# Semaphore declarations and the GpSimd statements of the finish stage (attention scaling and the low half of the FFN activation)

A Trainium2 kernel in raw Bass, reviewed for correctness before it was run.

## The reference

~~~python
import numpy as np
import jax
import jax.numpy as jnp
def _softmax(x, axis=-1):
    return jax.nn.softmax(x, axis=axis)
def _gelu(x):
    return jax.nn.gelu(x, approximate=True)
def _silu(x):
    return jax.nn.silu(x)
def _sigmoid(x):
    return jax.nn.sigmoid(x)
def _layernorm(x, axis=-1, eps=1e-05):
    m = jnp.mean(x, axis=axis, keepdims=True)
    v = jnp.var(x, axis=axis, keepdims=True)
    return (x - m) / jnp.sqrt(v + eps)
def _scatter_add(tgt, idx, src, axis=0):
    return tgt.at[idx].add(src)
def _segment_sum(src, seg, n):
    return jax.ops.segment_sum(src, seg, n)
kernel_name = 'mk_seq_postln_d1_jaxref_r4_68da40'
def setup_inputs(seed: int=0):
    np.random.seed(seed)
    _w = jnp.asarray
    def _L0_attn_setup():
        import jax, jax.numpy as jnp
        from jax import lax
        import numpy as np
        import math
        EMBED_DIM = 256
        NUM_HEADS = 16
        REDUCTION = 2
        key = jax.random.key(seed)
        ks = jax.random.split(key, 11)
        B, N, C = (2, 1024, EMBED_DIM)
        s = 1.0 / math.sqrt(C)
        return {'x': jax.random.normal(ks[0], (B, N, C), jnp.float32), 'q_w': jax.random.normal(ks[1], (C, C), jnp.float32) * s, 'q_b': jax.random.normal(ks[2], (C,), jnp.float32) * s, 'k_w': jax.random.normal(ks[3], (C, C), jnp.float32) * s, 'k_b': jax.random.normal(ks[4], (C,), jnp.float32) * s, 'v_w': jax.random.normal(ks[5], (C, C), jnp.float32) * s, 'v_b': jax.random.normal(ks[6], (C,), jnp.float32) * s, 'conv_w': jax.random.normal(ks[7], (C, 1, 3), jnp.float32) * 0.5, 'conv_b': jax.random.normal(ks[8], (C,), jnp.float32) * 0.1, 'out_w': jax.random.normal(ks[9], (C, C), jnp.float32) * s, 'out_b': jax.random.normal(ks[10], (C,), jnp.float32) * s}
    _L0_attn_in = _L0_attn_setup()
    def _L0_ffn_setup():
        import jax, jax.numpy as jnp
        import numpy as np
        B, S, H, F, G = (8, 512, 256, 1024, 128)
        EPS = 1e-05
        def _dequant(q, scales, g):
            K, N = q.shape
            w = (q.astype(jnp.float32) - 128.0).reshape(K // g, g, N) * scales[:, None, :]
            return w.reshape(K, N)
        key = jax.random.key(seed)
        ks = jax.random.split(key, 8)
        x = jax.random.normal(ks[0], (B, S, H), dtype=jnp.float32)
        ln_gamma = jnp.ones((H,), jnp.float32)
        ln_beta = jnp.zeros((H,), jnp.float32)
        fc1_q = jax.random.randint(ks[1], (H, F), 0, 64, dtype=jnp.int32)
        fc2_q = jax.random.randint(ks[2], (F, H), 0, 64, dtype=jnp.int32)
        fc1_scales = jax.random.uniform(ks[3], (H // G, F), jnp.float32) * 0.02 + 0.001
        fc2_scales = jax.random.uniform(ks[4], (F // G, H), jnp.float32) * 0.02 + 0.001
        fc1_bias = jax.random.normal(ks[5], (F,), jnp.float32) * 0.02
        fc2_bias = jax.random.normal(ks[6], (H,), jnp.float32) * 0.02
        return {'x': x, 'ln_gamma': ln_gamma, 'ln_beta': ln_beta, 'fc1_q': fc1_q, 'fc1_scales': fc1_scales, 'fc1_bias': fc1_bias, 'fc2_q': fc2_q, 'fc2_scales': fc2_scales, 'fc2_bias': fc2_bias}
    _L0_ffn_in = _L0_ffn_setup()
    _d = {'L0_attn_x': _L0_attn_in['x'], 'L0_attn_q_w': _L0_attn_in['q_w'], 'L0_attn_q_b': _L0_attn_in['q_b'], 'L0_attn_k_w': _L0_attn_in['k_w'], 'L0_attn_k_b': _L0_attn_in['k_b'], 'L0_attn_v_w': _L0_attn_in['v_w'], 'L0_attn_v_b': _L0_attn_in['v_b'], 'L0_attn_conv_w': _L0_attn_in['conv_w'], 'L0_attn_conv_b': _L0_attn_in['conv_b'], 'L0_attn_out_w': _L0_attn_in['out_w'], 'L0_attn_out_b': _L0_attn_in['out_b'], 'L0_ffn_ln_gamma': _L0_ffn_in['ln_gamma'], 'L0_ffn_ln_beta': _L0_ffn_in['ln_beta'], 'L0_ffn_fc1_q': _L0_ffn_in['fc1_q'], 'L0_ffn_fc1_scales': _L0_ffn_in['fc1_scales'], 'L0_ffn_fc1_bias': _L0_ffn_in['fc1_bias'], 'L0_ffn_fc2_q': _L0_ffn_in['fc2_q'], 'L0_ffn_fc2_scales': _L0_ffn_in['fc2_scales'], 'L0_ffn_fc2_bias': _L0_ffn_in['fc2_bias']}
    _x0 = _d['L0_attn_x']
    _d['L0_attn_x'] = jax.random.normal(jax.random.fold_in(jax.random.key(seed), 1), (8, 2048, 256), dtype=_x0.dtype)
    del _x0
    return _d
def reference(L0_attn_x, L0_attn_q_w, L0_attn_q_b, L0_attn_k_w, L0_attn_k_b, L0_attn_v_w, L0_attn_v_b, L0_attn_conv_w, L0_attn_conv_b, L0_attn_out_w, L0_attn_out_b, L0_ffn_ln_gamma, L0_ffn_ln_beta, L0_ffn_fc1_q, L0_ffn_fc1_scales, L0_ffn_fc1_bias, L0_ffn_fc2_q, L0_ffn_fc2_scales, L0_ffn_fc2_bias):
    def _L0_attn_ref(x, q_w, q_b, k_w, k_b, v_w, v_b, conv_w, conv_b, out_w, out_b):
        import jax, jax.numpy as jnp
        from jax import lax
        import numpy as np
        import math
        EMBED_DIM = 256
        NUM_HEADS = 16
        REDUCTION = 2
        B, N, C = x.shape
        H = NUM_HEADS
        D = C // H
        scale = 1.0 / math.sqrt(D)
        q = x @ q_w.T + q_b
        xd = jnp.transpose(x, (0, 2, 1))
        xd = lax.conv_general_dilated(xd, conv_w, window_strides=(REDUCTION,), padding=[(1, 1)], feature_group_count=C, dimension_numbers=('NCH', 'OIH', 'NCH'))
        xd = xd + conv_b[None, :, None]
        xd = jnp.transpose(xd, (0, 2, 1))
        k = xd @ k_w.T + k_b
        v = xd @ v_w.T + v_b
        Nk = k.shape[1]
        q = q.reshape(B, N, H, D).transpose(0, 2, 1, 3)
        k = k.reshape(B, Nk, H, D).transpose(0, 2, 1, 3)
        v = v.reshape(B, Nk, H, D).transpose(0, 2, 1, 3)
        att = jnp.einsum('bhnd,bhmd->bhnm', q, k) * scale
        att = jax.nn.softmax(att, axis=-1)
        out = jnp.einsum('bhnm,bhmd->bhnd', att, v)
        out = out.transpose(0, 2, 1, 3).reshape(B, N, C)
        return out @ out_w.T + out_b
    def _L0_ffn_ref(x, ln_gamma, ln_beta, fc1_q, fc1_scales, fc1_bias, fc2_q, fc2_scales, fc2_bias):
        import jax, jax.numpy as jnp
        import numpy as np
        B, S, H, F, G = (8, 512, 256, 1024, 128)
        EPS = 1e-05
        def _dequant(q, scales, g):
            K, N = q.shape
            w = (q.astype(jnp.float32) - 128.0).reshape(K // g, g, N) * scales[:, None, :]
            return w.reshape(K, N)
        residual = x
        mu = jnp.mean(x, axis=-1, keepdims=True)
        var = jnp.mean(jnp.square(x - mu), axis=-1, keepdims=True)
        h = (x - mu) * jax.lax.rsqrt(var + EPS) * ln_gamma + ln_beta
        hf = h.reshape(-1, H)
        w1 = _dequant(fc1_q, fc1_scales, G)
        y = hf @ w1 + fc1_bias
        y = jax.nn.silu(y)
        w2 = _dequant(fc2_q, fc2_scales, G)
        z = y @ w2 + fc2_bias
        return residual + 0.5 * z.reshape(residual.shape)
    x = L0_attn_x
    x = _layernorm(x + _L0_attn_ref(x, L0_attn_q_w, L0_attn_q_b, L0_attn_k_w, L0_attn_k_b, L0_attn_v_w, L0_attn_v_b, L0_attn_conv_w, L0_attn_conv_b, L0_attn_out_w, L0_attn_out_b), axis=-1)
    x = _layernorm(x + _L0_ffn_ref(x, L0_ffn_ln_gamma, L0_ffn_ln_beta, L0_ffn_fc1_q, L0_ffn_fc1_scales, L0_ffn_fc1_bias, L0_ffn_fc2_q, L0_ffn_fc2_scales, L0_ffn_fc2_bias), axis=-1)
    return x
_drawn_inputs = setup_inputs
def setup_inputs(seed=0):
    import zlib
    import numpy as np
    out = dict(_drawn_inputs(seed))
    spreads = {'L0_ffn_ln_gamma': (1.0, 0.2), 'L0_ffn_ln_beta': (0.0, 0.1)}
    factors = {'L0_attn_q_b': 26.569,
     'L0_attn_k_b': 200.0,
     'L0_attn_v_b': 3.293,
     'L0_attn_conv_b': 2.745,
     'L0_attn_out_b': 2.714,
     'L0_ffn_fc1_bias': 63.989,
     'L0_ffn_fc2_bias': 200.0}
    for name, (base, spread) in spreads.items():
        noise = np.random.default_rng([zlib.crc32(name.encode()), seed]).standard_normal(out[name].shape)
        drawn = base * np.exp(spread * noise) if base else spread * noise
        out[name] = jnp.asarray(drawn.astype(out[name].dtype))
    for name, factor in factors.items():
        out[name] = (out[name] * factor).astype(out[name].dtype)
    return out
~~~

## The kernel before

This version passed the check below.

Parts that the change does not touch are left out, as marked.

~~~python
from contextlib import ExitStack
from concourse import mybir
F32 = mybir.dt.float32
F32R = mybir.dt.float32r
I32 = mybir.dt.int32
ALU = mybir.AluOpType
ACT = mybir.ActivationFunctionType
AX = mybir.AxisListType
P = 128
B, N, C = 8, 2048, 256
H, D = 16, 16
NK = N // 2
F = 1024
QB = 512
NB = B * N // QB
BPB = N // QB
CC = C // P
FC = F // P
TT = QB // P
KB = QB // 2
KT = NK // P
G = 4
HG = H // G
KMAX = 3 * D
VC = 2 * D
DEN = NB * H // P
STEPS = G * KT
LEAD = 12
EPS = 1e-5
QB_C, KB_C, VB_C, CB_C, GA_C, BE_C, CW_C, B1_C = 0, 2, 4, 6, 8, 10, 12, 18
NCOLS = B1_C + FC
OB_R, B2_R, S1_R, S2_R = 0, C, 2 * C, 2 * C + CC * F
NROWS = S2_R + FC * C
def build_layer(nc, x, wq_t, wk_t, wv_t, wo_t, w1_q, w2_q, cols, rows, out):
    x_blk = x.rearrange("(n t p) c -> n p t c", t=TT, p=P)
    out_blk = out.rearrange("(n t p) c -> n p t c", t=TT, p=P)
    scratch = lambda name, shape: nc.dram_tensor(name, shape, F32, kind="Internal").ap()
# ... lines 38 to 44 left out
    with ExitStack() as whole:
        keep = lambda name, shape, dt=F32: whole.enter_context(nc.sbuf_tensor(name, shape, dt))
# ... lines 47 to 56 left out
        with ExitStack() as until_finish:
            room = lambda name, shape, dt=F32: until_finish.enter_context(nc.sbuf_tensor(name, shape, dt))
# ... lines 59 to 62 left out
            q_loaded = [until_finish.enter_context(nc.semaphore(f"q_loaded{g}")) for g in range(G)]
            kv_loaded = [until_finish.enter_context(nc.semaphore(f"kv_loaded{g}")) for g in range(G)]
# ... lines 65 to 68 left out
def stage(nc):
    ctx = ExitStack()
    sb = lambda name, shape, dt=F32: ctx.enter_context(nc.sbuf_tensor(name, shape, dt))
    ps = lambda name, shape: ctx.enter_context(nc.psum_tensor(name, shape, F32))
    sem = lambda name: ctx.enter_context(nc.semaphore(name))
# ... lines 74 to 88 left out
def setup(nc, e):
# ... lines 90 to 92 left out
    with ctx:
# ... lines 94 to 106 left out
        FH = FC // 2
# ... lines 108 to 129 left out
        def _(pool):
# ... lines 131 to 143 left out
            for i, (full, hi, lo) in enumerate(pieces):
                pool.wait_ge(hi_up, i + 1)
                pool.tensor_tensor(lo, full, hi.bitcast(F32), ALU.subtract)
        @block.scalar
        def _(act):
# ... lines 149 to 169 left out
        def _(dve):
            dve.wait_ge(consts, 3)
            dve.wait_ge(small_loaded, 2 * 16)
            for c in range(CC):
                dve.tensor_scalar(vb_wide[:, c, :], ones[:, :], col[:, VB_C + c:VB_C + c + 1], None,
                                  ALU.mult).then_inc(vb_up, 1)
            dve.tensor_scalar(qb_scaled[:, :], col[:, QB_C:QB_C + CC], float(D) ** -0.5, None, ALU.mult)
            dve.wait_ge(w1_loaded, (1 + CC) * 16)
            for c in range(CC):
                dve.scalar_tensor_tensor(out=w1_f[:, c, :], in0=w1_int[:, c, :], scalar=-128.0, in1=w1_s[:, c, :],
                                         op0=ALU.add, op1=ALU.mult).then_inc(w1_up, 1)
            for c in range(CC):
                dve.wait_ge(w1_up, c + 1)
                dve.tensor_scalar(w1_g[:, c, :], w1_f[:, c, :], col[:, GA_C + c:GA_C + c + 1], None,
                                  ALU.mult).then_inc(full_up, 1)
            for c in range(CC):
                dve.wait_ge(full_up, c + 1)
                dve.tensor_copy(pieces[c][1], pieces[c][0]).then_inc(hi_up, 1)
            for i, k in enumerate((0, FH)):
                dve.wait_ge(scaled, i + 1)
                dve.scalar_tensor_tensor(out=w2_f[:, k:k + FH, :], in0=w2_int[:, k:k + FH, :], scalar=-128.0,
                                         in1=w2_s[:, k:k + FH, :], op0=ALU.add, op1=ALU.mult).then_inc(full_up, 1)
            for i in range(CC, CC + 2):
                dve.wait_ge(full_up, i + 1)
# ... lines 194 to 199 left out
            dve.wait_ge(filled, 1)
            dve.tensor_scalar(b1_half[:, :], b1[:, :], 0.5, None, ALU.mult)
def project(nc, e):
    x_blk, col, ident, wq, wk, wv, qb_scaled = (
# ... lines 204 to 206 left out
    with ctx:
# ... lines 208 to 229 left out
        ST = 5 * 16
# ... lines 231 to 346 left out
        def _(dve):
            def convolve(b, j):
# ... lines 349 to 358 left out
                for c in range(CC):
                    dve.tensor_scalar(acc[0][:, c, :], x_t[i][:, c, 0:QB:2], w(c, 0), col[:, CB_C + c:CB_C + c + 1],
                                      ALU.mult, ALU.add).then_inc(acc_up, 1)
                for c in range(CC):
                    dve.wait_ge(acc_up, 2 * CC * m + c + 1)
                    dve.scalar_tensor_tensor(out=acc[1][:, c, :], in0=x_t[i][:, c, 1:QB:2], scalar=w(c, 1),
                                             in1=acc[0][:, c, :], op0=ALU.mult, op1=ALU.add).then_inc(acc_up, 1)
                for c in range(CC):
                    dve.wait_ge(acc_up, 2 * CC * m + CC + c + 1)
                    dve.scalar_tensor_tensor(out=conv[i][:, c, :], in0=x_t[i][:, c, 2:QB + 1:2], scalar=w(c, 2),
                                             in1=acc[1][:, c, :], op0=ALU.mult, op1=ALU.add).then_inc(conv_up, 1)
            def upper_halves(b, j):
                m, i = BPB * b + j, j % 2
# ... lines 372 to 379 left out
        def _(pool):
            for i in two:
                pool.memset(v_f[i][:, :, :, :], 1.0).then_inc(ones_up, 1)
            with pool.Fori(0, B) as b:
                for j in range(BPB):
# ... lines 385 to 387 left out
                    pool.tensor_tensor(q_lo[i][:, :, :], q_f[i][:, :, :], q_hi[i][:, :, :].bitcast(F32),
                                       ALU.subtract).then_inc(lo_up, 1)
                    pool.wait_ge(hi_up, 2 * m + 2)
                    pool.tensor_tensor(k_lo[i][:, :, :], k_f[i][:, :, :], k_hi[i][:, :, :].bitcast(F32),
                                       ALU.subtract).then_inc(lo_up, 1)
def attention(nc, e):
    o_d, all_dens, all_rdens, ident, q_s, k_s, v_s, q_loaded, kv_loaded = (
        e[k] for k in ("o_d", "all_dens", "all_rdens", "ident", "q_s", "k_s", "v_s", "q_loaded", "kv_loaded"))
    ctx, sb, ps, sem = stage(nc)
    with ctx:
        two, groups = range(2), range(G)
        RING = 3
# ... lines 400 to 406 left out
        score_ps = [ps(f"score_ps{i}", [P, 2, QB]) for i in two]
        spare_ps = [ps(f"spare_ps{i}", [P, QB]) for i in range(RING)]
        pv_ps = ps("pv_ps", [P, QB])
        m_loaded = [sem(f"m_loaded{g}") for g in groups]
# ... lines 411 to 413 left out
        scored, exped, pv_done, o_up = (sem(n) for n in ("scored", "exped", "pv_done", "o_up"))
        den_loaded, rden_up, rden_stored = sem("early_den_loaded"), sem("early_rden_up"), sem("early_rden_stored")
        begun = sem("sp_begun2")
        QL, KVL, ML, OS = 6 * 16, 7 * 16, 16, 16
        half_rows = range(2)
        TURN = (2 * KT - LEAD) % KT
        def bank(s, u):
            return spare_ps[(4 * s + u + (s - TURN - 1 + KT) // KT) % RING]
        assert (4 * STEPS + G) % RING == 0
        block = ctx.enter_context(nc.Block())
        @block.sync
        def _(sp):
# ... lines 426 to 467 left out
            one_block(NB - 1, False, None)
            sp.wait_ge(rden_up, DEN - 1)
            for k in range(DEN - 1):
                sp.dma_start(all_rdens[k], rdens[k][:, :]).then_inc(rden_stored, 16)
# ... lines 472 to 475 left out
        def _(pe):
            def first(n, part, u):
                g, r = part // KT % G, part % KT
                n1 = n + part // STEPS
                if r == 0 and u == 0:
                    pe.wait_ge(q_loaded[g], QL * (n1 + 1))
                    if isinstance(n1, int) and n1 == 0:
                        pe.wait_ge(kv_loaded[g], KVL)
                t, a, h, keys = r // 2, r % 2, u % 2, u // 2
                s = part - LEAD
                if s % KT == TURN + 1 and u == RING - 1 and s > TURN - KT:
                    pe.wait_ge(row_up, 1 + G * n + (s - TURN - 1 + KT) // KT + 1)
                else:
                    near = s % KT == TURN + 1 and u < RING - 1
                    pe.wait_ge(first_used, 4 * (STEPS * n + part) + u + 1 + near)
                pe.matmul(bank(s, u)[:, :], q_s[g][0:P - 1, 2 * a + h, t * P:(t + 1) * P],
                          k_s[g][0:P - 1, a, keys * 512:(keys + 1) * 512], start=True, stop=True)\
                    .then_inc(first_mm, 1)
            def turn_max(n, s, more):
                g = (s - TURN) // KT + 1
                pe.wait_ge(maxed, G * n + g + 1)
                pe.wait_ge(first_used, 4 * STEPS * n + (4 * (s + LEAD) + 2 if more else 4 * STEPS) + RING)
                pe.transpose(bank(s, 4)[0:TT * HG, 0:P], neg_max[g % 2][:, :], ident[:, :]).then_inc(turned, 1)
            def scores(n, s, a):
                n, s = (n + 1, 0) if s == STEPS else (n, s)
                g, t = s // KT, s % KT
                if t == 0 and a == 0:
                    pe.wait_ge(m_loaded[g], 1 + ML * (n + 1))
                pe.wait_ge(exped, 2 * (STEPS * n + s) + a + 1)
                for h in half_rows:
                    last = pe.matmul(score_ps[a][:, h, :], k_s[g][:, a, t * P:(t + 1) * P],
                                     q_s[g][:, 2 * a + h, :], start=True, stop=True)
                last.then_inc(scored, 1)
            def weigh(n, s):
                g, t = s // KT, s % KT
                if t == 0:
                    pe.wait_ge(o_up, 1 + G * n + g)
                pe.wait_ge(exped, 2 * (STEPS * n + s) + 4)
                for h in range(HG):
                    last = pe.matmul(pv_ps[h * VC:(h + 1) * VC, :], v_s[g][:, t, h, :], probs[s % 2][:, h, :],
                                     start=t == 0, stop=t == KT - 1)
                last.then_inc(pv_done, 1)
            def one_block(n, more):
                for s in range(STEPS):
                    ahead = more or s + LEAD < STEPS
                    follow = more or s + 1 < STEPS
                    if ahead:
                        first(n, s + LEAD, 0)
                    if follow:
                        scores(n, s + 1, 0)
                    if ahead:
                        first(n, s + LEAD, 1)
                    if follow:
                        scores(n, s + 1, 1)
                    if ahead:
                        first(n, s + LEAD, 2)
                    weigh(n, s)
                    if ahead:
                        first(n, s + LEAD, 3)
                    if s % KT == TURN and (more or s + KT < STEPS):
                        turn_max(n, s, more or s + LEAD < STEPS)
            pe.sem_inc(first_used, RING)
            pe.sem_inc(exped, 2)
            for part in range(LEAD):
                for u in range(4):
                    first(0, part, u)
                if part - LEAD == TURN - KT:
                    turn_max(0, part - LEAD, True)
            scores(0, 0, 0)
            scores(0, 0, 1)
            with pe.Fori(0, NB - 1) as n:
                one_block(n, True)
            one_block(NB - 1, False)
        @block.scalar
        def _(act):
            def exps(n, s):
                n, s = (n + 1, 0) if s == STEPS else (n, s)
                k = STEPS * n + s
                for a in range(2):
                    if a == 0:
                        act.wait_ge(pv_done, k + 1)
                    act.wait_ge(scored, 2 * k + a + 1)
                    nc.scalar.activation(probs[s % 2][:, 2 * a:2 * a + 2, :], score_ps[a][:, :, :], ACT.Exp)\
                        .then_inc(exped, 1)
            def one_block(n, more):
                for s in range(STEPS):
                    if more or s + 1 < STEPS:
                        exps(n, s + 1)
                    if s % KT == KT - 1:
                        g = s // KT
                        act.wait_ge(o_stored[g % 2], 1 + OS * 2 * n + OS * (g // 2))
                        act.wait_ge(pv_done, STEPS * n + s + 1 + 2)
                        nc.scalar.activation(o_sb[g % 2][:, :], pv_ps[:, :], ACT.Copy).then_inc(o_up, 1)
            act.sem_inc(pv_done, 2)
            exps(0, 0)
            with act.Fori(0, NB - 1) as n:
                one_block(n, True)
            one_block(NB - 1, False)
        @block.vector
        def _(dve):
            def maxima(n, part):
                g, r = part // KT % G, part % KT
                t, a = r // 2, r % 2
                for u in range(4):
                    h, keys = u % 2, u // 2
                    i = 4 * (STEPS * n + part) + u
                    dve.wait_ge(first_mm, i + 1)
                    c = (2 * a + h) * TT + t
                    dve.reduce_max(half_max[g % 2][:, c, keys:keys + 1], bank(part - LEAD, u)[:, :], AX.X)\
                        .then_inc(first_used, 1)
                if r == KT - 1:
                    dve.wait_ge(first_used, 4 * (STEPS * n + part + 1) + RING)
                    dve.tensor_reduce(neg_max[g % 2][:, :], half_max[g % 2][:, :, :], AX.X, ALU.max, negate=True)\
                        .then_inc(maxed, 1)
            def rows(n, s):
                g = (s - TURN) // KT + 1
                n, g = (n + 1, 0) if g == G else (n, g)
                slot, full = (g - 2, n + 1) if g >= 2 else (g + 2, n)
                dve.wait_ge(m_loaded[slot], 1 + ML * full)
                dve.wait_ge(turned, G * n + g + 1)
                dve.tensor_copy(max_row[g % 2][:, :], bank(s, 4)[0:TT * HG, 0:P]).then_inc(row_up, 1)
            def one_block(n, more):
                for s in range(STEPS):
                    if more or s + LEAD < STEPS:
                        maxima(n, s + LEAD)
                    if s % KT == TURN and (more or s + KT < STEPS):
                        rows(n, s)
            for part in range(LEAD):
                maxima(0, part)
                if part - LEAD == TURN - KT:
                    rows(0, part - LEAD)
            with dve.Fori(0, NB - 1) as n:
                one_block(n, True)
            one_block(NB - 1, False)
            dve.wait_ge(den_loaded, 16 * (DEN - 1))
            for k in range(DEN - 1):
                dve.reciprocal(rdens[k][:, :], dens[k][:, :]).then_inc(rden_up, 1)
def finish(nc, e):
    x_blk, out_blk, o_d, rden_d, all_dens, all_rdens, ident, wo = (
        e[k] for k in ("x_blk", "out_blk", "o_d", "rden_d", "all_dens", "all_rdens", "ident", "wo"))
    w1_hi, w1_lo, w2_hi, w2_lo, b1, b1_half, ob, b2_half, minus_half = (
        e[k] for k in ("w1_hi", "w1_lo", "w2_hi", "w2_lo", "b1", "b1_half", "ob", "b2_half", "minus_half"))
    ctx, sb, ps, sem = stage(nc)
    with ctx:
        two = range(2)
        RING = 4
        UNROLL = 4
        x_in = [sb(f"x_res{i}", [P, TT, C]) for i in two]
        num = [sb(f"num{i}", [P, CC, QB]) for i in two]
        rden = [sb(f"rden{i}", [P, CC, QB]) for i in two]
        r1, x1, hid, r3 = (sb(name, [P, TT, C]) for name in ("r1", "x1", "hid", "r3"))
        x1_b2 = [sb(f"x1_b2_{i}", [P, TT, C]) for i in range(UNROLL)]
        h_hi, h_lo = sb("h_hi", [P, CC, QB], F32R), sb("h_lo", [P, CC, QB], F32R)
        tanh, y = [sb(f"tanh{i}", [P, QB]) for i in two], [sb(f"y{i}", [P, QB]) for i in two]
        act_f = [sb(f"act_f{i}", [P, QB]) for i in range(RING)]
        a_hi = [sb(f"a_hi{i}", [P, FC, QB], F32R) for i in two]
        a_lo = [sb(f"a_lo{i}", [P, FC, QB], F32R) for i in two]
        y_out = [sb(f"y_out{i}", [P, TT, C]) for i in two]
        dens, rdens = sb("last_dens", [P, QB]), sb("last_rdens", [P, QB])
        stats = [sb(f"stats{i}", [P, TT, 6]) for i in range(3)]
        mv = [sb(f"mv{i}", [P, TT, 2]) for i in range(3)]
        var_e = [sb(f"var_e{i}", [P, TT]) for i in range(3)]
        rstd = [sb(f"rstd{i}", [P, TT]) for i in range(3)]
        proj_ps = [ps(f"proj_ps{i}", [P, 2, C]) for i in two]
        ht_ps = [ps(f"ht_ps{c}", [P, QB]) for c in range(CC)]
        fc1_ps = [ps(f"fc1_ps{i}", [P, QB]) for i in two]
        fc2_ps = [ps(f"fc2_ps{i}", [P, 2, C]) for i in two]
        den_loaded, rden_stored = sem("den_loaded"), sem("rden_stored")
        in_loaded = [sem(f"in_loaded{i}") for i in two]
        out_stored = [sem(f"out_stored{i}") for i in two]
        rden_up, attn_up, xob_up, proj_mm, r1_up = (sem(n) for n in ("rden_up", "attn_up", "xob_up", "proj_mm", "r1_up"))
        st = [sem(f"st{i}") for i in range(3)]
        pw = [sem(f"pw{i}") for i in range(3)]
        x1_up, x1b_up, hid_up, ht_mm, hhi_up, hlo_up = (
            sem(n) for n in ("x1_up", "x1b_up", "hid_up", "ht_mm", "hhi_up", "hlo_up"))
        fc1_mm, pre_up, act_up, ahi_up, alo_up, fc2_mm, r3_up, y_up = (
            sem(n) for n in ("fc1_mm", "pre_up", "act_up", "ahi_up", "alo_up", "fc2_mm", "r3_up", "y_up"))
        sp_begun = sem("sp_begun3")
        LD = (1 + 2 * CC) * 16
        SN = 2 * TT + 1
        FIRST, LAST = -2, NB + 1
        TURNS = (NB - 4) // UNROLL
        block = ctx.enter_context(nc.Block())
        class Round:
            def __init__(self, i, k):
                self.i, self.k, self.n = i, k, UNROLL * i + 2 + k
            def has(self, d):
                return not isinstance(self.i, int) or 0 <= self.n + d < NB
            def buf(self, d, count=2):
                return (2 + self.k + d) % count
            def pair(self, d):
                return 2 * self.i + (2 + self.k + d) // 2
        def rounds(eng, body):
            for n in range(FIRST, 2):
                body(Round(0, n - 2))
            with eng.Fori(0, TURNS) as i:
                for k in range(UNROLL):
                    body(Round(i, k))
            for n in range(2 + UNROLL * TURNS, LAST + 1):
                body(Round(TURNS, n - 2 - UNROLL * TURNS))
        @block.sync
        def _(sp):
            def load(n, j):
                sp.dma_start(x_in[j][:, :, :], x_blk[n]).then_inc(in_loaded[j], 16)
                for c in range(CC):
                    heads = slice(c * P // D, (c + 1) * P // D)
                    sp.dma_start(num[j][:, c, :], o_d[n][heads, 0:D, :]).then_inc(in_loaded[j], 16)
                    each_row = rden_d[n][heads, :].unsqueeze(1).to_broadcast([P // D, D, QB])
                    sp.dma_start(rden[j][:, c, :], each_row).then_inc(in_loaded[j], 16)
            def body(r):
                n = r.n
                if r.has(0) and r.has(2):
                    sp.wait_ge(r1_up, 2 * n + 3)
                    sp.wait_ge(sp_begun, 1)
                    load(n + 2, r.buf(2))
                if r.has(-2):
                    sp.wait_ge(y_up, 1 + TT * n - TT)
                    sp.wait_ge(sp_begun, 1)
                    sp.dma_start(out_blk[n - 2], y_out[r.buf(-2)][:, :, :]).then_inc(out_stored[r.buf(-2)], 16)
            sp.sem_inc(sp_begun, 1)
            for given in (fc1_mm, ht_mm, *out_stored, hlo_up, r1_up, r3_up, x1b_up, y_up):
                sp.sem_inc(given, 1)
            sp.sem_inc(fc2_mm, 3)
            for j in two:
                load(j, j)
            sp.dma_start(dens[:, :], all_dens[DEN - 1]).then_inc(den_loaded, 16)
            sp.wait_ge(rden_up, 1)
            sp.dma_start(all_rdens[DEN - 1], rdens[:, :]).then_inc(rden_stored, 16)
            sp.wait_ge(rden_stored, 16)
            rounds(sp, body)
            for j in two:
                sp.wait_ge(out_stored[j], 1 + 16 * NB // 2)
        @block.tensor
        def _(pe):
            def project_out(n, j):
                pe.wait_ge(attn_up, n + 1)
                pe.wait_ge(r1_up, 1 + 2 * n)
                for t in range(TT):
                    for c in range(CC):
                        last = pe.matmul(proj_ps[t // 2][:, t % 2, :], num[j][:, c, t * P:(t + 1) * P], wo[:, c, :],
                                         start=c == 0, stop=c == CC - 1)
                    if t % 2:
                        last.then_inc(proj_mm, 1)
            def turn_hidden(n):
                pe.wait_ge(hid_up, TT * n + TT)
                pe.wait_ge(hlo_up, 1 + CC * n)
                for c in range(CC):
                    for t in range(TT):
                        last = pe.transpose(ht_ps[c][:, t * P:(t + 1) * P], hid[:, t, c * P:(c + 1) * P], ident[:, :])
                    last.then_inc(ht_mm, 1)
            def fc1(n, f):
                if f == 0:
                    pe.wait_ge(hlo_up, 1 + CC * n + CC)
                pe.wait_ge(pre_up, FC * 2 * n + 2 * f + 2)
                cut = slice(f * P, (f + 1) * P)
                pairs = [(w, h, c) for c in range(CC) for w, h in ((w1_hi, h_hi), (w1_lo, h_hi), (w1_hi, h_lo))]
                for i, (w, h, c) in enumerate(pairs):
                    last = pe.matmul(fc1_ps[f % 2][:, :], w[:, c, cut], h[:, c, :], start=i == 0,
                                     stop=i == len(pairs) - 1)
                last.then_inc(fc1_mm, 1)
            def fc2(n, j, part):
                if part == 0:
                    pe.wait_ge(alo_up, FC * n + FC + RING)
                    pe.wait_ge(r3_up, 1 + 2 * n)
                t, half = part // 2, part % 2
                cut = slice(t * P, (t + 1) * P)
                for f in range(half * FC // 2, (half + 1) * FC // 2):
                    for i, (a, w) in enumerate(((a_hi, w2_hi), (a_hi, w2_lo), (a_lo, w2_hi))):
                        last = pe.matmul(fc2_ps[t // 2][:, t % 2, :], a[j][:, f, cut], w[:, f, :],
                                         start=f == 0 and i == 0, stop=f == FC - 1 and i == 2)
                if part % 4 == 3:
                    last.then_inc(fc2_mm, 1)
            def body(r):
                n = r.n
                for f in range(FC):
                    if r.has(0):
                        fc1(n, f)
                    if f == 0 and r.has(1):
                        project_out(n + 1, r.buf(1))
                    if f == FC - 1 and r.has(1):
                        turn_hidden(n + 1)
                    if r.has(-1):
                        for part in {FC - 2: (), FC - 1: (FC - 2, FC - 1)}.get(f, (f,)):
                            fc2(n - 1, r.buf(-1), part)
            rounds(pe, body)
        @block.scalar
        def _(act):
            def hidden_hi(n):
                act.wait_ge(fc1_mm, 1 + FC * n)
                for c in range(CC):
                    act.wait_ge(ht_mm, 1 + CC * n + c + 1)
                    nc.scalar.activation(h_hi[:, c, :], ht_ps[c][:, :], ACT.Copy).then_inc(hhi_up, 1)
            def body(r):
                n = r.n
                if r.has(0):
                    for f in range(FC):
                        act.wait_ge(act_up, FC * n + f + 1)
                        act.wait_ge(fc1_mm, 1 + FC * n + f + 1)
                        nc.scalar.activation(tanh[f % 2][:, :], fc1_ps[f % 2][:, :], ACT.Tanh,
                                             bias=b1_half[:, f:f + 1], scale=0.5).then_inc(pre_up, 1)
                        nc.scalar.activation(y[f % 2][:, :], fc1_ps[f % 2][:, :], ACT.Identity,
                                             bias=b1[:, f:f + 1]).then_inc(pre_up, 1)
                if r.has(1):
                    hidden_hi(n + 1)
            act.sem_inc(pre_up, 4)
            act.sem_inc(act_up, 2)
            rounds(act, body)
        @block.vector
        def _(dve):
            def statistics(n, k, src):
                for t in range(TT):
                    dve.bn_stats(stats[k][:, t, :], src[:, t, :]).then_inc(st[k], 1)
                dve.drain()
                for t in range(TT):
                    dve.bn_aggr(mv[k][:, t, :], stats[k][:, t, :]).then_inc(st[k], 1)
                dve.wait_ge(st[k], SN * n + 2 * TT)
                dve.tensor_scalar(var_e[k][:, :], mv[k][:, :, 1], EPS, None, ALU.add).then_inc(st[k], 1)
            def normalise(n, k, src, dst, up):
                dve.wait_ge(pw[k], n + 1)
                for t in range(TT):
                    dve.tensor_scalar(dst[:, t, :], src[:, t, :], mv[k][:, t, 0:1], rstd[k][:, t:t + 1],
                                      ALU.subtract, ALU.mult).then_inc(up, 1)
            def residual_1(n, j):
                dve.wait_ge(xob_up, n + 1)
                for a in two:
                    dve.wait_ge(proj_mm, 2 * n + a + 1)
                    dve.tensor_tensor(r1[:, 2 * a:2 * a + 2, :], proj_ps[a][:, :, :], x_in[j][:, 2 * a:2 * a + 2, :],
                                      ALU.add).then_inc(r1_up, 1)
            def residual_3(n, slot):
                dve.wait_ge(x1b_up, 1 + n + 1)
                dve.wait_ge(y_up, 1 + TT * n)
                for a in two:
                    dve.wait_ge(fc2_mm, 2 * n + a + 1 + 3)
                    dve.tensor_tensor(r3[:, 2 * a:2 * a + 2, :], fc2_ps[a][:, :, :],
                                      x1_b2[slot][:, 2 * a:2 * a + 2, :], ALU.add).then_inc(r3_up, 1)
            def hidden_lo(n):
                for c in range(CC):
                    dve.wait_ge(hhi_up, CC * n + c + 1)
                    dve.tensor_tensor(h_lo[:, c, :], ht_ps[c][:, :], h_hi[:, c, :].bitcast(F32), ALU.subtract)\
                        .then_inc(hlo_up, 1)
            def activate(n, j, f):
                dve.wait_ge(alo_up, FC * n + f + 1)
                dve.wait_ge(pre_up, FC * 2 * n + 2 * f + 2 + 4)
                dve.scalar_tensor_tensor(out=act_f[f % RING][:, :], in0=tanh[f % 2][:, :], scalar=1.0,
                                         in1=y[f % 2][:, :], op0=ALU.add, op1=ALU.mult).then_inc(act_up, 1)
                if f == 0:
                    dve.wait_ge(fc2_mm, 2 * n + 1)
                dve.wait_ge(act_up, FC * n + f + 3)
                dve.tensor_copy(a_hi[j][:, f, :], act_f[f % RING][:, :]).then_inc(ahi_up, 1)
            def body(r):
                n = r.n
                tile = (lambda f: activate(n, r.buf(0), f)) if r.has(0) else (lambda f: None)
                if r.has(-2):
                    residual_3(n - 2, r.buf(-2, UNROLL))
                tile(0)
                if r.has(-2):
                    dve.wait_ge(r3_up, 2 * n - 1)
                    statistics(n - 2, 2, r3)
                if r.has(1):
                    residual_1(n + 1, r.buf(1))
                    dve.wait_ge(r1_up, 2 * n + 5)
                    statistics(n + 1, 0, r1)
                tile(1)
                if r.has(1):
                    dve.wait_ge(x1b_up, 1 + n + 1)
                    normalise(n + 1, 0, r1, x1, x1_up)
                tile(2)
                if r.has(1):
                    dve.wait_ge(x1_up, TT * n + 2 * TT)
                    statistics(n + 1, 1, x1)
                tile(3)
                if r.has(1):
                    dve.wait_ge(ht_mm, 1 + CC * n + CC)
                    normalise(n + 1, 1, x1, hid, hid_up)
                tile(4)
                if r.has(-2):
                    dve.wait_ge(out_stored[r.buf(-2)], 1 + 16 * r.pair(-2))
                    normalise(n - 2, 2, r3, y_out[r.buf(-2)], y_up)
                tile(5)
                tile(6)
                if r.has(1):
                    hidden_lo(n + 1)
                tile(7)
            dve.sem_inc(alo_up, RING)
            dve.wait_ge(den_loaded, 16)
            dve.reciprocal(rdens[:, :], dens[:, :]).then_inc(rden_up, 1)
            rounds(dve, body)
        @block.gpsimd
        def _(pool):
            def root(n, k):
                pool.wait_ge(st[k], SN * (n + 1))
                pool.tensor_tensor(rstd[k][:, :], var_e[k][:, :], minus_half[:, :], ALU.pow).then_inc(pw[k], 1)
            def lower(n, j, f):
                pool.wait_ge(ahi_up, FC * n + f + 1)
                pool.tensor_tensor(a_lo[j][:, f, :], act_f[f % RING][:, :], a_hi[j][:, f, :].bitcast(F32), ALU.subtract)\
                    .then_inc(alo_up, 1)
            def body(r):
                n = r.n
                tile = (lambda f: lower(n, r.buf(0), f)) if r.has(0) else (lambda f: None)
                tile(0)
                if r.has(-2):
                    root(n - 2, 2)
                if r.has(1):
                    root(n + 1, 0)
                tile(1)
                tile(2)
                if r.has(1):
                    root(n + 1, 1)
                tile(3)
                if r.has(2):
                    j = r.buf(2)
                    pool.wait_ge(in_loaded[j], LD * (r.pair(2) + 1))
                    pool.tensor_tensor(num[j][:, :, :], num[j][:, :, :], rden[j][:, :, :], ALU.mult).then_inc(attn_up, 1)
                tile(4)
                if r.has(2):
                    pool.tensor_tensor(x_in[j][:, :, :], x_in[j][:, :, :], ob[:, :, :], ALU.add).then_inc(xob_up, 1)
                tile(5)
                if r.has(1):
                    pool.wait_ge(x1_up, TT * n + 2 * TT)
                    pool.tensor_tensor(x1_b2[r.buf(1, UNROLL)][:, :, :], x1[:, :, :], b2_half[:, :, :], ALU.add)\
                        .then_inc(x1b_up, 1)
                tile(6)
                tile(7)
            rounds(pool, body)
def kernel(L0_attn_x, L0_attn_q_w, L0_attn_q_b, L0_attn_k_w, L0_attn_k_b, L0_attn_v_w, L0_attn_v_b, L0_attn_conv_w,
           L0_attn_conv_b, L0_attn_out_w, L0_attn_out_b, L0_ffn_ln_gamma, L0_ffn_ln_beta, L0_ffn_fc1_q,
           L0_ffn_fc1_scales, L0_ffn_fc1_bias, L0_ffn_fc2_q, L0_ffn_fc2_scales, L0_ffn_fc2_bias):
    import numpy as np
    import concourse.bacc as bacc
    from concourse.bass_utils import run_bass_kernel_spmd
    def by_channel(v):
        return np.asarray(v).reshape(-1, P).T
    conv_w = np.asarray(L0_attn_conv_w).reshape(CC, P, 3).transpose(1, 0, 2).reshape(P, 3 * CC)
    cols = np.concatenate([by_channel(v) for v in (L0_attn_q_b, L0_attn_k_b, L0_attn_v_b, L0_attn_conv_b,
                                                   L0_ffn_ln_gamma, L0_ffn_ln_beta)]
                          + [conv_w, by_channel(L0_ffn_fc1_bias)], axis=1)
    rows = np.concatenate([np.asarray(v).reshape(1, -1) for v in (L0_attn_out_b, L0_ffn_fc2_bias, L0_ffn_fc1_scales,
                                                                  L0_ffn_fc2_scales)], axis=1)
    arrays = {
        "x": np.asarray(L0_attn_x).reshape(B * N, C),
        "wq_t": np.asarray(L0_attn_q_w).T, "wk_t": np.asarray(L0_attn_k_w).T,
        "wv_t": np.asarray(L0_attn_v_w).T, "wo_t": np.asarray(L0_attn_out_w).T,
        "w1_q": np.asarray(L0_ffn_fc1_q), "w2_q": np.asarray(L0_ffn_fc2_q),
        "cols": cols, "rows": rows,
    }
    arrays = {k: np.ascontiguousarray(v) for k, v in arrays.items()}
    nc = bacc.Bacc("TRN2", target_bir_lowering=False, num_devices=1)
    args = {k: nc.dram_tensor(k + "_in", v.shape, mybir.dt.from_np(v.dtype), kind="ExternalInput").ap()
            for k, v in arrays.items()}
    out = nc.dram_tensor("y_out_d", (B * N, C), F32, kind="ExternalOutput").ap()
    build_layer(nc, out=out, **args)
    r = run_bass_kernel_spmd(nc, [{k + "_in": v for k, v in arrays.items()}], core_ids=[0])
    return r.results[0]["y_out_d"].reshape(B, N, C)
~~~

## The change

The edit tidies the finish stage so that its long statements fit the line width used elsewhere in the file. The unpacking of five semaphores is broken over two lines, and two GpSimd `tensor_tensor` calls with their `then_inc` are rewrapped. Operands, operators, semaphores and issue order are meant to stay as they were, so the instruction streams should match those of the previous version.

~~~diff
--- before.py
+++ after.py
@@ -642,9 +642,10 @@
         fc2_ps = [ps(f"fc2_ps{i}", [P, 2, C]) for i in two]
         den_loaded, rden_stored = sem("den_loaded"), sem("rden_stored")
         in_loaded = [sem(f"in_loaded{i}") for i in two]
         out_stored = [sem(f"out_stored{i}") for i in two]
-        rden_up, attn_up, xob_up, proj_mm, r1_up = (sem(n) for n in ("rden_up", "attn_up", "xob_up", "proj_mm", "r1_up"))
+        rden_up, attn_up, xob_up, proj_mm, r1_up = (
+            sem(n) for n in ("rden_up", "attn_up", "xob_up", "proj_mm", "r1_up"))
         st = [sem(f"st{i}") for i in range(3)]
         pw = [sem(f"pw{i}") for i in range(3)]
         x1_up, x1b_up, hid_up, ht_mm, hhi_up, hlo_up = (
             sem(n) for n in ("x1_up", "x1b_up", "hid_up", "ht_mm", "hhi_up", "hlo_up"))
@@ -866,10 +867,10 @@
                 pool.wait_ge(st[k], SN * (n + 1))
                 pool.tensor_tensor(rstd[k][:, :], var_e[k][:, :], minus_half[:, :], ALU.pow).then_inc(pw[k], 1)
             def lower(n, j, f):
                 pool.wait_ge(ahi_up, FC * n + f + 1)
-                pool.tensor_tensor(a_lo[j][:, f, :], act_f[f % RING][:, :], a_hi[j][:, f, :].bitcast(F32), ALU.subtract)\
-                    .then_inc(alo_up, 1)
+                pool.tensor_tensor(a_lo[j][:, f, :], act_f[f % RING][:, :], a_hi[j][:, f, :].bitcast(F32),
+                                   ALU.subtract).then_inc(alo_up, 1)
             def body(r):
                 n = r.n
                 tile = (lambda f: lower(n, r.buf(0), f)) if r.has(0) else (lambda f: None)
                 tile(0)
@@ -884,9 +885,10 @@
                 tile(3)
                 if r.has(2):
                     j = r.buf(2)
                     pool.wait_ge(in_loaded[j], LD * (r.pair(2) + 1))
-                    pool.tensor_tensor(num[j][:, :, :], num[j][:, :, :], rden[j][:, :, :], ALU.mult).then_inc(attn_up, 1)
+                    pool.tensor_tensor(num[j][:, :, :], num[j][:, :, :], rden[j][:, :, :], ALU.mult)\
+                        .then_inc(attn_up, 1)
                 tile(4)
                 if r.has(2):
                     pool.tensor_tensor(x_in[j][:, :, :], x_in[j][:, :, :], ob[:, :, :], ALU.add).then_inc(xob_up, 1)
                 tile(5)
~~~

## The check

The check is the build for the chip, then a run in the instruction-level simulator with its race detector on. The run must end, and the outputs must be finite and agree with the reference within bounds. The ways it can end:

A. it passes
B. a data race: two accesses to the same memory (SBUF, PSUM or DRAM) that nothing orders, a PSUM bank conflict among them
C. a semaphore race: a wait that different increments can meet, or an increment or clear that is not ordered with a wait and can change what the wait sees
D. deadlock or hang: instructions wait on each other for ever, whether the build finds the cycle, the simulator stops, or the run times out
E. NaN or inf turns up in an output or on the way
F. wrong values: finite, but they differ from the reference by more than the check allows
G. a read of memory that was never written or still holds another tile's data, or an access out of bounds
H. the build refuses the kernel: no space, an operand or instruction that the hardware rules do not allow, or a check of the builder such as low-precision accumulation
I. the chip stops the program with an error

## The review, before the run

The diff touches three statements in `finish`. The risk is that a rewrap altered an operand, an increment or an allocation order, so each was compared token by token and then set against its waits.

**Semaphore unpacking.** `rden_up, attn_up, xob_up, proj_mm, r1_up = (sem(n) for n in (...))` still has five targets and five names in the same order. The opening parenthesis ends the first line, so the expression continues legally. Unpacking drains the generator at once, so the `nc.semaphore` calls happen at the same point, between `out_stored` and `st`. Names and numbering are unchanged.

**`lower`.** The call is still `a_lo[j][:, f, :]` from `act_f[f % RING]` minus `a_hi[j][:, f, :].bitcast(F32)`, with `ALU.subtract` as the last argument. `.then_inc(alo_up, 1)` still hangs on the returned instruction.
- VectorE starts with `dve.sem_inc(alo_up, RING)`, which is 4, and each block adds FC = 8.
- `activate` waits for `FC * n + f + 1`. Less the 4, this means the subtraction four tiles earlier has finished, so its slot of the four-slot `act_f` ring is free.
- `fc2` waits for `FC * n + FC + RING`, which is every low half of block n.
- `lower` itself waits for `ahi_up` at `FC * n + f + 1`, so `a_hi` is written before it is read.

**Attention scaling.** The call is still `num *= rden`. The backslash directly precedes the newline, and `.then_inc(attn_up, 1)` continues the same expression.
- One load makes `LD = (1 + 2 * CC) * 16` = 80 increments.
- For round n = -2, k = -4, so `buf(2)` is 0 and `pair(2)` is 0, and the wait is 80.
- For n = 0 the buffer is 0 again, the pair is 1 and the wait is 160.
- For n = 2 (i = 0, k = 0) the pair is 2 and the wait is 240, the third load into buffer 0.
- `project_out` waits for `attn_up` at n + 1, one increment per block.

**Trips.** NB = 32 and TURNS = 7. The prologue covers rounds -2 to 1, the loop 2 to 29 and the tail 30 to 33. `has(2)` therefore lets the scaling run for blocks 0 to 31, once each.

**Reuse in flight.** `load(n + 2, ...)` waits for `r1_up` at `2 * n + 3`. With one increment given up front, that is both halves of block n's residual. Those follow `proj_mm`, so `num` and `x_in` of that buffer have been read. `rden` was read before `attn_up` rose.

**Variable `j`.** It is still assigned inside the first `if r.has(2)` and read inside the second, which has the same condition.

**Checked and safe, in a line each:**
- PSUM: `proj_ps`, `ht_ps`, `fc1_ps` and `fc2_ps` take two banks each, eight in all, as before.
- GpSimd and PSUM: the Trainium skill's "PSUM — Partial Sum Buffer" says GpSimd cannot reach PSUM. All operands of both rewrapped calls come from `sb`.
- Dtypes: `a_lo` and `a_hi` remain F32R, with the same bitcast on the subtrahend.
- Numerics: no constant, operator or operand order changed.
- Initialisation: no buffer, memset or load was added or removed.
- Parts left out of the listing: the diff has no hunk there, so they are the text that already passed.

The place that deserves the least trust is the rewrapped call in `lower`, because a parenthesis closed too early could drop `ALU.subtract` or attach `then_inc` to the access pattern. The parenthesis closes after `ALU.subtract`, so neither happens. The emitted program is the one that passed.

Chances: A 98%, B 0.4%, C 0.3%, D 0.3%, E 0.1%, F 0.4%, G 0.1%, H 0.3%, I 0.1%.

Forecast: A.

## The result

The version passed the check.

## Which parts matter

Each of these was run through the same check:

- the change without its part at lines 646 to 646 (from `rden_up, attn_up, xob_up, proj_mm, r1_up = (sem(n) for n in ("rden_up"`) of the kernel before: passed the check
- the change without its part at lines 870 to 871 (from `pool.tensor_tensor(a_lo[j][:, f, :], act_f[f % RING][:, :], a_hi[j][:,`) of the kernel before: passed the check
- the change without its part at lines 888 to 888 (from `pool.tensor_tensor(num[j][:, :, :], num[j][:, :, :], rden[j][:, :, :],`) of the kernel before: passed the check

## Why

The change only lays out three statements differently. The version before passed, the whole change passed, and so did each version with one of the three parts put back. No part is needed for the pass and none spoils it in the combinations run; no version with one part alone was run. That the emitted instructions are the same follows from reading the statements, since Python drops line breaks inside parentheses and after a backslash. No instruction listing is printed.

**Semaphore names.** The targets are `rden_up, attn_up, xob_up, proj_mm, r1_up` and the strings come in the same order. The new text opens a parenthesis at the end of the first line and closes it on the second. The five semaphores are still made after `out_stored` and before `st`. A lost name would have left five targets for four values, which Python refuses at the unpacking (not run).

**The low half.** The new text ends in `ALU.subtract).then_inc(alo_up, 1)`. All three operands, the operator and the increment stay.
- `lower` first waits for `ahi_up` at `FC * n + f + 1`, so the `a_hi` tile it reads has been written.
- VectorE gives `alo_up` 4 up front. The wait `dve.wait_ge(alo_up, FC * n + f + 1)` in `activate` then demands the low half of four tiles earlier, which is the last read of that `act_f` slot.
- Had the increment been lost, `alo_up` would have stayed at 4. In block 0 the waits for tiles 0 to 3 ask for 1 to 4 and pass. The wait for tile 4 asks for 5 and would never be met. In code order VectorE stands at the head of `activate` for f = 4, and the missing increment belongs to GpSimd's `lower` for f = 0, which is earlier (not run).
- Had the two inputs been exchanged, the low half would have had the wrong sign and the values would have been finite but less exact (not run).

**The scaling by the reciprocal.** The multiplication still ends in `ALU.mult)`, and the next line holds `.then_inc(attn_up, 1)`.
- Each load gives 5 increments of 16, so `LD` is 80. For buffer 0, rounds -2, 0 and 2 wait for 80, 160 and 240, the full counts of the first, second and third loads into it.
- `has(2)` holds for rounds -2 to 29, so `attn_up` rises 32 times. `project_out` asks for n + 1, with n from 0 to 31.
- The buffer is loaded again only after `sp.wait_ge(r1_up, 2 * n + 3)`. With one increment given up front and two per block, that is block n's whole residual, which follows `proj_mm`.
- Had the increment been lost, TensorE would have stood for ever at `pe.wait_ge(attn_up, n + 1)` for block 0 in round -1. The missing increment belongs to GpSimd's multiplication in round -2, one round earlier (not run).
- A blank after the backslash would have stopped the file from being parsed (not run).

The evidence does not compare the instruction streams of the two versions, and it gives no error figures, so the margin within the bounds is unknown. The left-out lines are covered by the passes, not by reading.

## On a chip

By the code, the rewrapped statements ask for the same instructions, so this change gives a chip run no new reason to differ from the version before. No chip run of either version is shown, so timing and numerics on silicon stay open.

## The review in hindsight

The forecast was right. What decided it was the comparison token by token: the same operands, the closing parenthesis after `ALU.subtract`, the backslash directly before the newline, and `then_inc` still applied to the instruction that the call returns.

The counts that followed also hold. They give 80, 160 and 240 for `in_loaded`, 32 increments of `attn_up`, and a lead of 4 on `alo_up`. They were not needed to judge a rewrap, but they show what each statement has to deliver.

The review chose `lower` as the place of least trust and closed that doubt with the text of the call. The run with that part left out passes as well, which agrees with the part having no effect. No real flaw is to be named. The closing claim that the emitted program is the one that passed is a conclusion from reading, which the runs support but do not print.

## What to carry to other kernels

When a change only rewraps statements, compare the tokens: operands, operator, the place of the closing parenthesis, and the semaphore and amount of each `then_inc`. Check the number and order of names wherever an unpacking is split, and that a backslash ends its line. Check also that indentation, the waits and the order of the statements are unchanged. Here all of that matched, and the whole change and the three runs with one part left out passed; such a match says nothing of faults that the earlier version may itself hold.
